# A change to a kernel

A Trainium2 kernel in Tile. Each change is traced through the code before it is run; then its result is given, and at the end why.

## The inputs

From the reference program:

~~~python
kernel_name = 'mk_conv_preact_d1_conv_nchw32_a35970'
def setup_inputs(seed: int = 0):
    np.random.seed(seed)
    _w = jnp.asarray
    def _rec_inputs():
        import jax
        import jax.numpy as jnp
        _gk = jax.random.key(seed)
        x = -0.0002928 + 1 * jax.random.normal(jax.random.fold_in(_gk, 1), (8, 32, 128, 128), jnp.float32)
        return x
    x = _rec_inputs()
    def _L0_conv_setup():
        import jax, jax.numpy as jnp
        import numpy as np
        key = jax.random.key(seed)
        k1, k2, k3 = jax.random.split(key, 3)
        x = jax.random.normal(k1, (8, 32, 128, 128), dtype=jnp.float32)
        weight = jax.random.normal(k2, (32, 32, 3, 3), dtype=jnp.float32)
        bias = jax.random.normal(k3, (32,), dtype=jnp.float32)
        return {'x': x, 'weight': weight, 'bias': bias, 'stride': 1, 'padding': 1}
    _L0_conv_all = _L0_conv_setup()
    _L0_conv_in = {k: v for k, v in _L0_conv_all.items() if k in ('weight', 'bias', )}
    del _L0_conv_all
    return {
        "x": x,
        "L0_conv_weight": _L0_conv_in["weight"],
        "L0_conv_bias": _L0_conv_in["bias"],
    }
~~~

## The kernel

This version passes the check below.

~~~python
import concourse.bass as bass
from concourse import mybir
F32 = mybir.dt.float32
AF = mybir.ActivationFunctionType
ALU = mybir.AluOpType
P = 128
EPS = 1e-5
FFT = 256
STATS = 8
BANK = 512
NSIGN = 8
LANDED = 16
class Queues:
    def __init__(self, nc):
        self.nc = nc
        self.names = {"pe": nc.tensor, "dve": nc.vector, "act": nc.scalar, "pool": nc.gpsimd, "sp": nc.sync}
        self.sems = {}
        self.done = {}
        self.seen = {name: {} for name in self.names}
        for name in self.names:
            if name != "sp":
                self.sems[name] = nc.alloc_semaphore(f"done_{name}")
                self.done[name] = 0
    def semaphore(self, name):
        self.sems[name] = self.nc.alloc_semaphore(name)
        self.done[name] = 0
    def _learn(self, name, token):
        for of, value in token.items():
            self.seen[name][of] = max(self.seen[name].get(of, 0), value)
    def __call__(self, name, emit, *needs, mark=False, adds=None):
        engine, seen = self.names[name], self.seen[name]
        waits = {}
        for token, of in needs:
            if seen.get(of, 0) < token[of]:
                waits[of] = max(waits.get(of, 0), token[of])
        for token, of in needs:
            self._learn(name, token)
        waits = list(waits.items())
        for of, value in waits[:-1]:
            engine.wait_ge(self.sems[of], value)
        op = emit(engine)
        if waits:
            of, value = waits[-1]
            op.wait_op(self.sems[of], value, "sem-ge")
        if adds is not None:
            of, by = adds, LANDED
        elif mark:
            of, by = name, 1
        else:
            return None
        op.then_inc(self.sems[of], by)
        self.done[of] += by
        return {**seen, of: self.done[of]}, of
def conv_preact_kernel(nc: bass.Bass, x: bass.AP, wb: bass.AP, out: bass.AP):
    NPAIR, _, _, H, W = x.shape
    B = 2 * NPAIR
    C = P // 4
    LO = (FFT - 2 * H) // 4 - 1
    N = H - LO
    ROWS = 11
    NCHUNK = N // ROWS
    NSTAT = H // STATS
    def sbuf(name, *shape):
        return nc.alloc_sbuf_tensor(name, list(shape), F32).ap()
    def psum(name, *shape):
        return nc.alloc_psum_tensor(name, list(shape), F32).ap()
    put = Queues(nc)
    pairs = [sbuf(f"x{pair}", P, 2, H, W) for pair in range(NPAIR)]
    xts = [pairs[img // 2][:, img % 2] for img in range(B)]
    wb_sb = sbuf("wb_sb", C, 9 * C + 4 * (1 + NSIGN))
    loaded = {}
    def load(to, of):
        name = f"load{len(put.sems)}"
        put.semaphore(name)
        return put("sp", lambda sp: sp.dma_start(to, of), adds=name)
    for img in range(2):
        loaded[img] = []
        for half in range(2):
            rows = slice(half * H // 2, (half + 1) * H // 2)
            loaded[img].append((rows.stop, load(xts[img][:, rows, :], x[0, :, img, rows, :])))
            if img == 0 and half == 0:
                weights_in = load(wb_sb, wb)
    for img in range(2):
        loaded[2 + img] = [(H, load(xts[2 + img], x[1, :, img]))]
    for pair in range(2, NPAIR):
        loaded[2 * pair] = loaded[2 * pair + 1] = [(H, load(pairs[pair], x[pair]))]
    def rows_in(img, last):
        return [token for k, (_, token) in enumerate(loaded[img]) if k == 0 or loaded[img][k - 1][0] < last]
    pair = sbuf("pair", P, P // 2, 2)
    w_sb = sbuf("w_sb", P, 4 * P)
    eps = sbuf("eps", P, 1)
    avg = sbuf("avg", P, P)
    warm = sbuf("warm", P, 1)
    pair_ok = put("pool", lambda e: e.memset(pair, 0.125), mark=True)
    for step, base in ((-1, 0), (1, 1)):
        pair_ok = put(
            "pool",
            lambda e: e.affine_select(
                out=pair, in_=pair, pattern=[[2 * step, P // 2], [0, 2]], base=base,
                channel_multiplier=-step, compare_op=ALU.is_ge, fill=0.0,
            ),
            pair_ok, mark=True,
        )
    w_zero = put("pool", lambda e: e.memset(w_sb, 0.0), mark=True)
    eps_ok = put("dve", lambda e: e.memset(eps, EPS * FFT * FFT), mark=True)
    pair2 = pair.rearrange("p a b -> p (a b)")
    sums = put(
        "dve", lambda e: e.tensor_add(avg[:, 0 : 2 * C], pair2[:, 0 : 2 * C], pair2[:, 2 * C : 4 * C]),
        pair_ok, mark=True,
    )
    sums = put(
        "dve", lambda e: e.tensor_add(avg[:, 2 * C : 3 * C], avg[:, 0:C], avg[:, C : 2 * C]), sums, mark=True
    )
    for k in (0, 1, 3):
        avg_ok = put(
            "dve", lambda e: e.tensor_copy(avg[:, k * C : (k + 1) * C], avg[:, 2 * C : 3 * C]), sums, mark=True
        )
    put("act", lambda e: e.activation(warm, eps, AF.Sqrt), eps_ok)
    bs_sb = sbuf("bs_sb", P, 1 + NSIGN)
    bias_sb, signs = bs_sb[:, 0:1], bs_sb[:, 1:]
    taps = wb_sb[:, 0 : 9 * C].rearrange("p (a b o) -> p a b o", a=3, b=3)
    w6 = w_sb.rearrange("p (dr dc r q o) -> p dr dc r q o", dr=2, dc=2, r=2, q=2)
    places = {
        0: ((0, slice(0, 1), slice(2, 3)), (1, slice(0, 2), slice(0, 2))),
        1: ((0, slice(0, 2), slice(1, 3)), (1, slice(1, 2), slice(0, 1))),
    }
    def spread(to, of):
        return put("act", lambda e: e.activation(to, of, AF.Identity), weights_in, w_zero, mark=True)
    for q in range(4):
        rin, cin = q // 2, q % 2
        to = slice(q * C, (q + 1) * C)
        of = 9 * C + q * (1 + NSIGN)
        bias_ok = spread(bs_sb[to, :], wb_sb[:, of : of + 1 + NSIGN])
        for dr, r, a in places[rin]:
            for dc, c, b in places[cin]:
                w_ok = spread(w6[to, dr, dc, r, c, :], taps[:, a, b, :])
    gs = [sbuf(f"g{k}", P, N, N) for k in range(2)]
    stats = [sbuf(f"stats{img}", P, NSTAT, 6) for img in range(B)]
    mvs = [sbuf(f"mv{k}", P, 2) for k in range(B)]
    terms = [sbuf(f"terms{k}", P, NSIGN + 1) for k in range(B)]
    squares = [sbuf(f"square{k}", P, NSIGN - 1) for k in range(B)]
    variances = [sbuf(f"var{k}", P, 2) for k in range(B)]
    stds = [sbuf(f"std{k}", P, 1) for k in range(B)]
    rstds = [sbuf(f"rstd{k}", P, 2) for k in range(B)]
    pss = [psum(f"ps{k}", P, NCHUNK, BANK) for k in range(2)]
    ps_ms = psum("ps_m", P, BANK)
    ps_w = psum("ps_w", P, BANK)
    stats_ok, terms_ok, group_ok, means_read, normal, conv_ok, biased, added = {}, {}, {}, {}, {}, {}, {}, {}
    warm_ok = None
    def take_stats(img):
        for s in range(NSTAT):
            stats_ok[img] = put(
                "dve",
                lambda e: e.bn_stats(
                    stats[img][:, s, :],
                    xts[img][:, STATS * s : STATS * (s + 1), :].rearrange("p h w -> p (h w)"),
                ),
                *rows_in(img, STATS * (s + 1)), mark=s == NSTAT - 1,
            )
    def aggregate(img):
        mv, t = mvs[img], terms[img]
        mv_ok = put(
            "dve", lambda e: e.bn_aggr(mv, stats[img].rearrange("p n s -> p (n s)")), stats_ok[img], mark=True
        )
        put("act", lambda e: e.activation(t[:, 0:NSIGN], signs, AF.Identity, scale=mv[:, 0:1]), mv_ok, bias_ok)
        terms_ok[img] = put(
            "act",
            lambda e: e.activation(t[:, NSIGN:], mv[:, 1:2], AF.Identity, bias=eps, scale=float(FFT * FFT)),
            mark=True,
        )
    def group(img):
        group_ok[img] = put(
            "pe",
            lambda e: e.matmul(ps_ms[:, 0 : NSIGN + 1], avg, terms[img], start=True, stop=True),
            terms_ok[img], avg_ok, *means_read.get(img - 1, ()), mark=True,
        )
    def normalize(img):
        xt, g, var, std, rstd = xts[img], gs[img % 2], variances[img], stds[img], rstds[img]
        square_ok = put(
            "act",
            lambda e: e.activation(squares[img], ps_ms[:, 1:NSIGN], AF.Square, accum_out=var[:, 0:1]),
            group_ok[img], mark=True,
        )
        copied = put(
            "dve", lambda e: e.tensor_copy(var[:, 1:2], ps_ms[:, NSIGN : NSIGN + 1]), square_ok, mark=True
        )
        std_ok = put(
            "act", lambda e: e.activation(std, var[:, 0:1], AF.Sqrt, bias=var[:, 1:2]), square_ok, copied, mark=True
        )
        rstd_ok = put("dve", lambda e: e.reciprocal(rstd[:, 0:1], std), std_ok, mark=True)
        shift_ok = put(
            "act",
            lambda e: e.activation(rstd[:, 1:2], ps_ms[:, 0:1], AF.Identity, scale=rstd[:, 0:1]),
            rstd_ok, mark=True,
        )
        means_read[img] = (copied, shift_ok)
        normal[img] = []
        for rows in (slice(0, ROWS + 1), slice(ROWS + 1, N)):
            normal[img].append(
                put(
                    "act",
                    lambda e: e.activation(
                        g[:, rows, :], xt[:, LO + rows.start : LO + rows.stop, LO:W], AF.Identity,
                        bias=rstd[:, 1:2], scale=rstd[:, 0:1],
                    ),
                    shift_ok, *rows_in(img, H), *conv_ok.get(img - 2, ()), mark=True,
                )
            )
    def add_bias(img):
        xt = xts[img]
        low = xt[:, N:H, :].rearrange("p h w -> p (h w)")
        right = xt[:, 0:N, N:W]
        free = [*normal[img]] + ([warm_ok] if img == 0 else [])
        biased[img] = [
            put("act", lambda e: e.activation(part, part, AF.Identity, bias=bias_sb), *free, mark=True)
            for part in (low, right)
        ]
    def multiply(img, n):
        g = gs[img % 2]
        ps = pss[img % 2][:, n, 0 : ROWS * N].rearrange("p (r w) -> p r w", w=N)
        for k in range(4):
            dr, dc = k // 2, k % 2
            rows = min(ROWS, N - dr - n * ROWS)
            top = n * ROWS + dr
            needs = [w_ok, normal[img][min(n, 1)]] + added.get(img - 2, [])
            ok = put(
                "pe",
                lambda e: e.matmul(
                    ps[:, 0:rows, 0 : N - dc], w_sb[:, k * P : (k + 1) * P],
                    g[:, top : top + rows, dc:N],
                    start=(k == 0), stop=(k == 3),
                ),
                *needs, mark=k == 3,
            )
        conv_ok[img] = [ok]
    def add(img, first, last):
        part = xts[img][:, first * ROWS : last * ROWS, 0:N].rearrange("p (n r) w -> p n r w", r=ROWS)
        ps = pss[img % 2][:, first:last, 0 : ROWS * N].rearrange("p n (r w) -> p n r w", w=N)
        ok = put(
            "dve",
            lambda e: e.scalar_tensor_tensor(part, in0=ps, scalar=bias_sb, in1=part, op0=ALU.add, op1=ALU.add),
            *conv_ok[img], bias_ok, mark=True,
        )
        added.setdefault(img, []).append(ok)
    put.semaphore("stored")
    def store(to, of, *needs):
        return put("sp", lambda sp: sp.dma_start(to, of), *needs, adds="stored")
    def finished(*imgs):
        return [token for img in imgs for token in (*biased[img], *added[img])]
    def keep_warm(first, times):
        piece = xts[0][:, first : first + STATS, :].rearrange("p h w -> p (h w)")
        for _ in range(times):
            ok = put(
                "pe", lambda e: e.matmul(ps_w, avg, piece, start=True, stop=True),
                avg_ok, *rows_in(0, H), mark=True,
            )
        return ok
    keep_warm(H // 2, 2)
    take_stats(0)
    aggregate(0)
    group(0)
    warm_ok = keep_warm(0, 1)
    normalize(0)
    add_bias(0)
    take_stats(1)
    for img in range(B):
        more = img + 1 < B
        multiply(img, 0)
        multiply(img, 1)
        if more:
            aggregate(img + 1)
        if img:
            add(img - 1, 0, NCHUNK)
            if img == 2 or img == 4:
                store(out[img // 2 - 1], pairs[img // 2 - 1], *finished(img - 2, img - 1))
            elif img > 4:
                store(out[(img - 1) // 2, :, (img - 1) % 2], xts[img - 1], *finished(img - 1))
        if more:
            group(img + 1)
            normalize(img + 1)
            add_bias(img + 1)
        multiply(img, 2)
        if img + 2 < B:
            take_stats(img + 2)
    xt, to = xts[B - 1], out[NPAIR - 1, :, 1]
    store(to[:, N:H, :], xt[:, N:H, :], biased[B - 1][0])
    add(B - 1, 0, 2)
    add(B - 1, 2, NCHUNK)
    stored = store(to[:, 0:N, :], xt[:, 0:N, :], biased[B - 1][1], *added[B - 1])
    seen = {**put.seen["sp"]}
    for of, value in stored[0].items():
        seen[of] = max(seen.get(of, 0), value)
    assert all(seen.get(of, 0) == done for of, done in put.done.items()), (seen, put.done)
    nc.sync.wait_ge(put.sems["stored"], put.done["stored"])
    numbers = sorted(sem.num for sem in put.sems.values())
    assert numbers == list(range(numbers[0], numbers[0] + len(numbers)))
    nc.sync.sem_clear(range(numbers[0], numbers[-1] + 1))
def kernel(x, L0_conv_weight, L0_conv_bias):
    import numpy as np
    import concourse.bacc as bacc
    from concourse.bass_utils import run_bass_kernel_spmd
    x = np.asarray(x)
    B, C, H, W = x.shape
    weight = np.asarray(L0_conv_weight)
    bits = [(-1.0) ** (np.arange(4 * C) // k % 2) for k in (2 * C, C, 1)]
    signs = -np.ones((4 * C, NSIGN), x.dtype)
    for k in range(1, NSIGN):
        signs[:, k] = FFT * np.prod([b for j, b in enumerate(bits) if k >> j & 1], axis=0)
    arrays = {
        "x_dram": np.ascontiguousarray(
            x.reshape(B // 2, 2, C, H // 2, 2, W // 2, 2).transpose(0, 4, 6, 2, 1, 3, 5)
        ).reshape(B // 2, 4 * C, 2, H // 2, W // 2),
        "wb_dram": np.concatenate(
            [
                weight.transpose(1, 2, 3, 0).reshape(C, 9 * C),
                np.concatenate(
                    [np.broadcast_to(np.asarray(L0_conv_bias).reshape(C, 1), (4, C, 1)),
                     signs.reshape(4, C, NSIGN)],
                    axis=2,
                ).transpose(1, 0, 2).reshape(C, 4 * (1 + NSIGN)),
            ],
            axis=1,
        ),
    }
    nc = bacc.Bacc("TRN2", target_bir_lowering=False, num_devices=1)
    args = [
        nc.dram_tensor(name, a.shape, mybir.dt.from_np(a.dtype), kind="ExternalInput").ap()
        for name, a in arrays.items()
    ]
    shape = arrays["x_dram"].shape
    args.append(nc.dram_tensor("out_dram", shape, F32, kind="ExternalOutput").ap())
    conv_preact_kernel(nc, *args)
    r = run_bass_kernel_spmd(nc, [arrays], core_ids=[0])
    out = np.asarray(r.results[0]["out_dram"]).reshape(B // 2, 2, 2, C, 2, H // 2, W // 2)
    return np.ascontiguousarray(out.transpose(0, 4, 3, 5, 1, 6, 2)).reshape(B, C, H, W)
~~~

## The check

Each version is built for the chip and then run in the instruction-level simulator with its race detector on. The run must end, and the outputs must be finite and agree with the reference within bounds. A version can fail by a data race, a semaphore race, a deadlock, NaN or inf, wrong values, a read of memory that it has not written, or a refusal by the build. The simulator fills memory that was never written with NaN and refuses most reads of bytes that still belong to an earlier tile. Tile gives a tile its slot at its first write; tiles of one tag take their slots in the order in which the code first writes them, while other ready work may be reordered; a deadlock over slots is found when the kernel is built. The race detector takes semaphore waits and drains, with what follows from them, as order. Queue order serves between TensorE's matmuls and transposes, except in the row-tile case below; on another engine it does not order a compute instruction's write after an earlier compute instruction's read, whatever the distance. It also counts as data races, when nothing orders them, two engines on one PSUM bank and 32-partition quadrant, reads included; two matmuls from different row tiles of one tiling mode into one bank and quadrant; and two Pool instructions in which different Q7 cores both read or both write the same 16 partitions, the cores being counted from each operand's start partition. A wait on an engine's compute instruction covers its earlier compute instructions. Most reads of SBUF or PSUM bytes last written under another tensor's name are refused, padding included.

## Change 1, to the kernel above

~~~diff
--- before.py
+++ after.py
@@ -6,9 +6,8 @@
 P = 128
 EPS = 1e-5
 FFT = 256
-STATS = 8
+FILL = 8
 BANK = 512
-NSIGN = 8
 LANDED = 16
 class Queues:
     def __init__(self, nc):
@@ -17,6 +16,7 @@
         self.sems = {}
         self.done = {}
         self.seen = {name: {} for name in self.names}
+        self.kept = None
         for name in self.names:
             if name != "sp":
                 self.sems[name] = nc.alloc_semaphore(f"done_{name}")
@@ -29,6 +29,14 @@
             self.seen[name][of] = max(self.seen[name].get(of, 0), value)
     def __call__(self, name, emit, *needs, mark=False, adds=None):
         engine, seen = self.names[name], self.seen[name]
+        if name == "pe" and self.kept is not None:
+            self.kept.append((emit, [(of, token[of]) for token, of in needs if seen.get(of, 0) < token[of]], mark))
+            for token, of in needs:
+                self._learn(name, token)
+            if not mark:
+                return None
+            self.done[name] += 1
+            return {**seen, name: self.done[name]}, name
         waits = {}
         for token, of in needs:
             if seen.get(of, 0) < token[of]:
@@ -51,6 +59,45 @@
         op.then_inc(self.sems[of], by)
         self.done[of] += by
         return {**seen, of: self.done[of]}, of
+    def emit_loop(self, times, steps):
+        kept, self.kept = self.kept, None
+        size = len(kept) // times
+        assert size * times == len(kept)
+        rounds = [kept[k * size : (k + 1) * size] for k in range(times)]
+        seen, plan = {}, []
+        for place in range(size):
+            waits = {}
+            for k in range(times):
+                assert rounds[k][place][2] == rounds[0][place][2]
+                for of, value in rounds[k][place][1]:
+                    value -= k * steps[of]
+                    if value > seen.get(of, 0):
+                        seen[of] = waits[of] = value
+            plan.append(waits)
+        for waits in plan:
+            for of, value in waits.items():
+                assert 0 < value and value + (times - 1) * steps[of] <= self.done[of], (of, value)
+        engine = self.names["pe"]
+        values, at = {}, {}
+        for of in steps:
+            first = next(plan[place][of] for place in range(size) if of in plan[place])
+            values[of] = engine.alloc_register(f"value_{of}")
+            at[of] = first
+            engine.reg_mov(values[of], at[of])
+        begin = dict(at)
+        with engine.Fori(0, times):
+            for place in range(size):
+                emit, _, mark = rounds[0][place]
+                for of, value in plan[place].items():
+                    if value != at[of]:
+                        engine.reg_add(values[of], values[of], value - at[of])
+                        at[of] = value
+                    engine.wait_ge(self.sems[of], values[of])
+                op = emit(engine)
+                if mark:
+                    op.then_inc(self.sems["pe"], 1)
+            for of in steps:
+                engine.reg_add(values[of], values[of], begin[of] + steps[of] - at[of])
 def conv_preact_kernel(nc: bass.Bass, x: bass.AP, wb: bass.AP, out: bass.AP):
     NPAIR, _, _, H, W = x.shape
     B = 2 * NPAIR
@@ -59,7 +106,6 @@
     N = H - LO
     ROWS = 11
     NCHUNK = N // ROWS
-    NSTAT = H // STATS
     def sbuf(name, *shape):
         return nc.alloc_sbuf_tensor(name, list(shape), F32).ap()
     def psum(name, *shape):
@@ -67,7 +113,7 @@
     put = Queues(nc)
     pairs = [sbuf(f"x{pair}", P, 2, H, W) for pair in range(NPAIR)]
     xts = [pairs[img // 2][:, img % 2] for img in range(B)]
-    wb_sb = sbuf("wb_sb", C, 9 * C + 4 * (1 + NSIGN))
+    wb_sb = sbuf("wb_sb", C, 2, 9 * C)
     loaded = {}
     def load(to, of):
         name = f"load{len(put.sems)}"
@@ -79,19 +125,23 @@
             rows = slice(half * H // 2, (half + 1) * H // 2)
             loaded[img].append((rows.stop, load(xts[img][:, rows, :], x[0, :, img, rows, :])))
             if img == 0 and half == 0:
-                weights_in = load(wb_sb, wb)
+                weights_in = load(wb_sb[:, :, 0 : 6 * C + 1], wb)
     for img in range(2):
         loaded[2 + img] = [(H, load(xts[2 + img], x[1, :, img]))]
     for pair in range(2, NPAIR):
         loaded[2 * pair] = loaded[2 * pair + 1] = [(H, load(pairs[pair], x[pair]))]
     def rows_in(img, last):
         return [token for k, (_, token) in enumerate(loaded[img]) if k == 0 or loaded[img][k - 1][0] < last]
+    NUMBERS = 8 * H * W
     pair = sbuf("pair", P, P // 2, 2)
     w_sb = sbuf("w_sb", P, 4 * P)
     eps = sbuf("eps", P, 1)
     avg = sbuf("avg", P, P)
     warm = sbuf("warm", P, 1)
-    pair_ok = put("pool", lambda e: e.memset(pair, 0.125), mark=True)
+    bias_sb = sbuf("bias_sb", P, 1)
+    pilots = [sbuf(f"pilot{k}", P, 1) for k in range(2)]
+    eps_ok = put("pool", lambda e: e.memset(eps, EPS * FFT * FFT), mark=True)
+    pair_ok = put("pool", lambda e: e.memset(pair, 1.0 / NUMBERS), mark=True)
     for step, base in ((-1, 0), (1, 1)):
         pair_ok = put(
             "pool",
@@ -101,101 +151,114 @@
             ),
             pair_ok, mark=True,
         )
-    w_zero = put("pool", lambda e: e.memset(w_sb, 0.0), mark=True)
-    eps_ok = put("dve", lambda e: e.memset(eps, EPS * FFT * FFT), mark=True)
     pair2 = pair.rearrange("p a b -> p (a b)")
     sums = put(
-        "dve", lambda e: e.tensor_add(avg[:, 0 : 2 * C], pair2[:, 0 : 2 * C], pair2[:, 2 * C : 4 * C]),
+        "pool", lambda e: e.tensor_add(avg[:, 0 : 2 * C], pair2[:, 0 : 2 * C], pair2[:, 2 * C : 4 * C]),
         pair_ok, mark=True,
     )
     sums = put(
-        "dve", lambda e: e.tensor_add(avg[:, 2 * C : 3 * C], avg[:, 0:C], avg[:, C : 2 * C]), sums, mark=True
+        "pool", lambda e: e.tensor_add(avg[:, 2 * C : 3 * C], avg[:, 0:C], avg[:, C : 2 * C]), sums, mark=True
     )
     for k in (0, 1, 3):
         avg_ok = put(
-            "dve", lambda e: e.tensor_copy(avg[:, k * C : (k + 1) * C], avg[:, 2 * C : 3 * C]), sums, mark=True
-        )
+            "pool", lambda e: e.tensor_copy(avg[:, k * C : (k + 1) * C], avg[:, 2 * C : 3 * C]), sums, mark=True
+        )
+    none_ok = put("pool", lambda e: e.memset(wb_sb[:, 0, 6 * C + 1 :], 0.0), mark=True)
     put("act", lambda e: e.activation(warm, eps, AF.Sqrt), eps_ok)
-    bs_sb = sbuf("bs_sb", P, 1 + NSIGN)
-    bias_sb, signs = bs_sb[:, 0:1], bs_sb[:, 1:]
-    taps = wb_sb[:, 0 : 9 * C].rearrange("p (a b o) -> p a b o", a=3, b=3)
-    w6 = w_sb.rearrange("p (dr dc r q o) -> p dr dc r q o", dr=2, dc=2, r=2, q=2)
-    places = {
-        0: ((0, slice(0, 1), slice(2, 3)), (1, slice(0, 2), slice(0, 2))),
-        1: ((0, slice(0, 2), slice(1, 3)), (1, slice(1, 2), slice(0, 1))),
-    }
-    def spread(to, of):
-        return put("act", lambda e: e.activation(to, of, AF.Identity), weights_in, w_zero, mark=True)
-    for q in range(4):
-        rin, cin = q // 2, q % 2
-        to = slice(q * C, (q + 1) * C)
-        of = 9 * C + q * (1 + NSIGN)
-        bias_ok = spread(bs_sb[to, :], wb_sb[:, of : of + 1 + NSIGN])
-        for dr, r, a in places[rin]:
-            for dc, c, b in places[cin]:
-                w_ok = spread(w6[to, dr, dc, r, c, :], taps[:, a, b, :])
     gs = [sbuf(f"g{k}", P, N, N) for k in range(2)]
-    stats = [sbuf(f"stats{img}", P, NSTAT, 6) for img in range(B)]
-    mvs = [sbuf(f"mv{k}", P, 2) for k in range(B)]
-    terms = [sbuf(f"terms{k}", P, NSIGN + 1) for k in range(B)]
-    squares = [sbuf(f"square{k}", P, NSIGN - 1) for k in range(B)]
-    variances = [sbuf(f"var{k}", P, 2) for k in range(B)]
-    stds = [sbuf(f"std{k}", P, 1) for k in range(B)]
-    rstds = [sbuf(f"rstd{k}", P, 2) for k in range(B)]
+    sums = [sbuf(f"sums{k}", P, 2, 2) for k in range(2)]
+    unused = sbuf("unused", P, H * W)
+    origins = [sbuf(f"origin{img}", P, 1) for img in range(B)]
+    squares = [sbuf(f"square{img}", P, 1) for img in range(B)]
+    variances = [sbuf(f"var{img}", P, 1) for img in range(B)]
+    stds = [sbuf(f"std{img}", P, 1) for img in range(B)]
+    rstds = [sbuf(f"rstd{img}", P, 2) for img in range(B)]
     pss = [psum(f"ps{k}", P, NCHUNK, BANK) for k in range(2)]
     ps_ms = psum("ps_m", P, BANK)
     ps_w = psum("ps_w", P, BANK)
-    stats_ok, terms_ok, group_ok, means_read, normal, conv_ok, biased, added = {}, {}, {}, {}, {}, {}, {}, {}
-    warm_ok = None
-    def take_stats(img):
-        for s in range(NSTAT):
-            stats_ok[img] = put(
-                "dve",
-                lambda e: e.bn_stats(
-                    stats[img][:, s, :],
-                    xts[img][:, STATS * s : STATS * (s + 1), :].rearrange("p h w -> p (h w)"),
-                ),
-                *rows_in(img, STATS * (s + 1)), mark=s == NSTAT - 1,
-            )
-    def aggregate(img):
-        mv, t = mvs[img], terms[img]
-        mv_ok = put(
-            "dve", lambda e: e.bn_aggr(mv, stats[img].rearrange("p n s -> p (n s)")), stats_ok[img], mark=True
-        )
-        put("act", lambda e: e.activation(t[:, 0:NSIGN], signs, AF.Identity, scale=mv[:, 0:1]), mv_ok, bias_ok)
-        terms_ok[img] = put(
+    first_ok, pilot_ok, origin_ok, sums_ok, group_ok, means_read = {}, {}, {}, {}, {}, {}
+    normal, conv_ok, biased, added = {}, {}, {}, {}
+    def take_first(img, *needs):
+        first_ok[img] = put(
+            "pool", lambda e: e.tensor_copy(pilots[img % 2], xts[img][:, 0, 0:1]),
+            *rows_in(img, 1), *needs, *([pilot_ok[img - 2]] if img > 1 else []), mark=True,
+        )
+    def pilot(img):
+        pilot_ok[img] = put(
+            "pe", lambda e: e.matmul(ps_w[:, 0:1], avg, pilots[img % 2], start=True, stop=True),
+            first_ok[img], avg_ok, *([origin_ok[img - 1]] if img else []), mark=True,
+        )
+    def parts(img):
+        return [slice(0, H // 2), slice(H // 2, H)] if img == 0 else [slice(0, H)]
+    def sum_up(img):
+        sums_ok.setdefault(img, [])
+        for k, rows in enumerate(parts(img)):
+            piece = xts[img][:, rows, :].rearrange("p h w -> p (h w)")
+            sums_ok[img].append(
+                put(
+                    "dve",
+                    lambda e: e.tensor_reduce(sums[img % 2][:, k, 0:1], piece, mybir.AxisListType.X, ALU.add),
+                    *rows_in(img, rows.stop), *([group_ok[img - 2]] if img > 1 else []), mark=True,
+                )
+            )
+    def pilot_back(img):
+        origin_ok[img] = put(
             "act",
-            lambda e: e.activation(t[:, NSIGN:], mv[:, 1:2], AF.Identity, bias=eps, scale=float(FFT * FFT)),
-            mark=True,
-        )
+            lambda e: e.activation(origins[img], ps_w[:, 0:1], AF.Identity, scale=-float(NUMBERS // 8)),
+            pilot_ok[img], mark=True,
+        )
+    def sum_squares(img):
+        sums_ok.setdefault(img, [])
+        for k, rows in enumerate(parts(img)):
+            piece = xts[img][:, rows, :].rearrange("p h w -> p (h w)")
+            sums_ok[img].append(
+                put(
+                    "act",
+                    lambda e: e.activation(
+                        unused[:, rows.start * W : rows.stop * W], piece, AF.Square, bias=origins[img],
+                        accum_out=sums[img % 2][:, k, 1:2],
+                    ),
+                    origin_ok[img], *rows_in(img, rows.stop), *([group_ok[img - 2]] if img > 1 else []), mark=True,
+                )
+            )
     def group(img):
-        group_ok[img] = put(
-            "pe",
-            lambda e: e.matmul(ps_ms[:, 0 : NSIGN + 1], avg, terms[img], start=True, stop=True),
-            terms_ok[img], avg_ok, *means_read.get(img - 1, ()), mark=True,
-        )
-    def normalize(img):
-        xt, g, var, std, rstd = xts[img], gs[img % 2], variances[img], stds[img], rstds[img]
+        last = len(parts(img)) - 1
+        for k in range(last + 1):
+            group_ok[img] = put(
+                "pe",
+                lambda e, k=k: e.matmul(ps_ms[:, 0:2], avg, sums[img % 2][:, k, :], start=(k == 0), stop=(k == last)),
+                *sums_ok[img], avg_ok, *means_read.get(img - 1, ()), mark=k == last,
+            )
+    def take_std(img, between=lambda: None):
         square_ok = put(
             "act",
-            lambda e: e.activation(squares[img], ps_ms[:, 1:NSIGN], AF.Square, accum_out=var[:, 0:1]),
-            group_ok[img], mark=True,
-        )
-        copied = put(
-            "dve", lambda e: e.tensor_copy(var[:, 1:2], ps_ms[:, NSIGN : NSIGN + 1]), square_ok, mark=True
-        )
+            lambda e: e.activation(squares[img], ps_ms[:, 0:1], AF.Square, bias=origins[img]),
+            group_ok[img], origin_ok[img], mark=True,
+        )
+        var_ok = put(
+            "dve",
+            lambda e: e.tensor_scalar(variances[img], ps_ms[:, 1:2], squares[img], None, op0=ALU.subtract),
+            square_ok, mark=True,
+        )
+        between()
         std_ok = put(
-            "act", lambda e: e.activation(std, var[:, 0:1], AF.Sqrt, bias=var[:, 1:2]), square_ok, copied, mark=True
-        )
-        rstd_ok = put("dve", lambda e: e.reciprocal(rstd[:, 0:1], std), std_ok, mark=True)
+            "act",
+            lambda e: e.activation(stds[img], variances[img], AF.Sqrt, bias=eps, scale=float(FFT * FFT)),
+            var_ok, mark=True,
+        )
+        rstd_ok = put("dve", lambda e: e.reciprocal(rstds[img][:, 0:1], stds[img]), std_ok, mark=True)
         shift_ok = put(
-            "act",
-            lambda e: e.activation(rstd[:, 1:2], ps_ms[:, 0:1], AF.Identity, scale=rstd[:, 0:1]),
+            "dve",
+            lambda e: e.tensor_scalar(
+                rstds[img][:, 1:2], ps_ms[:, 0:1], rstds[img][:, 0:1], -1.0, op0=ALU.mult, op1=ALU.mult
+            ),
             rstd_ok, mark=True,
         )
-        means_read[img] = (copied, shift_ok)
+        means_read[img] = (shift_ok,)
+    def normalize(img):
+        xt, g, rstd = xts[img], gs[img % 2], rstds[img]
         normal[img] = []
-        for rows in (slice(0, ROWS + 1), slice(ROWS + 1, N)):
+        for rows in (slice(0, ROWS + 1), slice(ROWS + 1, N)) if img == 0 else (slice(0, N),):
             normal[img].append(
                 put(
                     "act",
@@ -203,16 +266,16 @@
                         g[:, rows, :], xt[:, LO + rows.start : LO + rows.stop, LO:W], AF.Identity,
                         bias=rstd[:, 1:2], scale=rstd[:, 0:1],
                     ),
-                    shift_ok, *rows_in(img, H), *conv_ok.get(img - 2, ()), mark=True,
+                    *means_read[img], *rows_in(img, H), *conv_ok.get(img - 2, ()), mark=True,
                 )
             )
     def add_bias(img):
         xt = xts[img]
         low = xt[:, N:H, :].rearrange("p h w -> p (h w)")
         right = xt[:, 0:N, N:W]
-        free = [*normal[img]] + ([warm_ok] if img == 0 else [])
+        free = [*normal[img], *sums_ok[img], bias_ok] + ([warm_ok] if img == 0 else [])
         biased[img] = [
-            put("act", lambda e: e.activation(part, part, AF.Identity, bias=bias_sb), *free, mark=True)
+            put("pool", lambda e: e.tensor_scalar(part, part, bias_sb, None, op0=ALU.add), *free, mark=True)
             for part in (low, right)
         ]
     def multiply(img, n):
@@ -222,10 +285,10 @@
             dr, dc = k // 2, k % 2
             rows = min(ROWS, N - dr - n * ROWS)
             top = n * ROWS + dr
-            needs = [w_ok, normal[img][min(n, 1)]] + added.get(img - 2, [])
+            needs = [normal[img][min(n, len(normal[img]) - 1)]] + added.get(img - 2, [])
             ok = put(
                 "pe",
-                lambda e: e.matmul(
+                lambda e, k=k, dc=dc, rows=rows, top=top: e.matmul(
                     ps[:, 0:rows, 0 : N - dc], w_sb[:, k * P : (k + 1) * P],
                     g[:, top : top + rows, dc:N],
                     start=(k == 0), stop=(k == 3),
@@ -247,41 +310,75 @@
         return put("sp", lambda sp: sp.dma_start(to, of), *needs, adds="stored")
     def finished(*imgs):
         return [token for img in imgs for token in (*biased[img], *added[img])]
-    def keep_warm(first, times):
-        piece = xts[0][:, first : first + STATS, :].rearrange("p h w -> p (h w)")
+    def keep_warm(first, times, *needs):
+        piece = xts[0][:, first : first + FILL, :].rearrange("p h w -> p (h w)")
         for _ in range(times):
             ok = put(
                 "pe", lambda e: e.matmul(ps_w, avg, piece, start=True, stop=True),
-                avg_ok, *rows_in(0, H), mark=True,
+                *rows_in(0, H), *needs, mark=True,
             )
         return ok
-    keep_warm(H // 2, 2)
-    take_stats(0)
-    aggregate(0)
+    take_first(0)
+    pilot(0)
+    pilot_back(0)
+    keep_warm(H // 2, 2, origin_ok[0])
+    sum_up(0)
+    sum_squares(0)
+    taps = wb_sb.rearrange("p t k -> p (t k)")[:, 0 : 15 * C].rearrange("p (a b o) -> p a b o", a=5, b=3)
+    w5 = w_sb.rearrange("p (dr dc r k) -> p dr dc r k", dr=2, dc=2, r=2)
+    places = {
+        0: ((0, slice(0, 1), slice(2, 3)), (1, slice(0, 2), slice(0, 2))),
+        1: ((0, slice(0, 2), slice(1, 3)), (1, slice(1, 2), slice(0, 1))),
+    }
+    w_zero = put("pool", lambda e: e.memset(w_sb, 0.0), mark=True)
+    for q in range(4):
+        rin, cin = q // 2, q % 2
+        to = slice(q * C, (q + 1) * C)
+        bias_ok = put("pool", lambda e: e.tensor_copy(bias_sb[to, :], wb_sb[:, 1, 6 * C : 6 * C + 1]), weights_in, mark=True)
+        for dc, c, b in places[cin]:
+            w_ok = put(
+                "pool",
+                lambda e: e.tensor_copy(
+                    w5[to, :, dc, :, c.start * C : c.stop * C],
+                    taps[:, 1 - rin : 5 - rin, b, :].rearrange("p (dr r) b o -> p dr r (b o)", dr=2),
+                ),
+                w_zero, none_ok, weights_in, mark=True,
+            )
+    take_first(1, w_ok)
     group(0)
-    warm_ok = keep_warm(0, 1)
+    warm_ok = keep_warm(0, 1, w_ok)
+    pilot(1)
+    take_std(0)
     normalize(0)
     add_bias(0)
-    take_stats(1)
+    pilot_back(1)
+    sum_squares(1)
+    sum_up(1)
+    put.kept = []
     for img in range(B):
         more = img + 1 < B
+        if img + 2 == B:
+            put.emit_loop(NPAIR - 1, {"act": 2 * 5, "dve": 2 * 5, "pool": 2 * 3})
         multiply(img, 0)
         multiply(img, 1)
-        if more:
-            aggregate(img + 1)
         if img:
             add(img - 1, 0, NCHUNK)
             if img == 2 or img == 4:
                 store(out[img // 2 - 1], pairs[img // 2 - 1], *finished(img - 2, img - 1))
             elif img > 4:
                 store(out[(img - 1) // 2, :, (img - 1) % 2], xts[img - 1], *finished(img - 1))
+        if img + 2 < B:
+            take_first(img + 2)
+            pilot(img + 2)
         if more:
             group(img + 1)
+            take_std(img + 1, (lambda: pilot_back(img + 2)) if img + 2 < B else (lambda: None))
             normalize(img + 1)
             add_bias(img + 1)
         multiply(img, 2)
         if img + 2 < B:
-            take_stats(img + 2)
+            sum_squares(img + 2)
+            sum_up(img + 2)
     xt, to = xts[B - 1], out[NPAIR - 1, :, 1]
     store(to[:, N:H, :], xt[:, N:H, :], biased[B - 1][0])
     add(B - 1, 0, 2)
@@ -302,24 +399,16 @@
     x = np.asarray(x)
     B, C, H, W = x.shape
     weight = np.asarray(L0_conv_weight)
-    bits = [(-1.0) ** (np.arange(4 * C) // k % 2) for k in (2 * C, C, 1)]
-    signs = -np.ones((4 * C, NSIGN), x.dtype)
-    for k in range(1, NSIGN):
-        signs[:, k] = FFT * np.prod([b for j, b in enumerate(bits) if k >> j & 1], axis=0)
     arrays = {
         "x_dram": np.ascontiguousarray(
             x.reshape(B // 2, 2, C, H // 2, 2, W // 2, 2).transpose(0, 4, 6, 2, 1, 3, 5)
         ).reshape(B // 2, 4 * C, 2, H // 2, W // 2),
         "wb_dram": np.concatenate(
             [
-                weight.transpose(1, 2, 3, 0).reshape(C, 9 * C),
-                np.concatenate(
-                    [np.broadcast_to(np.asarray(L0_conv_bias).reshape(C, 1), (4, C, 1)),
-                     signs.reshape(4, C, NSIGN)],
-                    axis=2,
-                ).transpose(1, 0, 2).reshape(C, 4 * (1 + NSIGN)),
+                weight.transpose(1, 2, 3, 0)[:, [1, 2, 0, 1]].reshape(C, 2, 6 * C),
+                np.stack([np.zeros_like(np.asarray(L0_conv_bias)), np.asarray(L0_conv_bias)], axis=1).reshape(C, 2, 1),
             ],
-            axis=1,
+            axis=2,
         ),
     }
     nc = bacc.Bacc("TRN2", target_bir_lowering=False, num_devices=1)
~~~

### Trace

1. Hunks, with H=W=64, B=8, C=32, LO=31, N=33, NCHUNK=3.
- Constants: `STATS` becomes `FILL`; `NSIGN` goes.
- `Queues`: PE instructions are kept and replayed by `emit_loop` with register waits on `act`, `dve`, `pool`.
- `wb_sb` is [32,2,288]; the load fills columns 0:193.
- Setup moves to Pool; new `bias_sb`, `pilots`, `none_ok`; the ACT `spread` goes.
- `bn_stats` is replaced by pilot, sums and squares: `sums`, `unused`, `origins`, `ps_w`, `ps_ms`.
- `normalize` is one piece for img>0; `add_bias` moves to Pool; `multiply` drops `w_ok`.
- Schedule: Pool copies build `w_sb`; images 0 to 5 loop on PE.
- Host: tap rows [1,2,0,1] plus a zero/bias column.

2. Weight layout. A flat row of `wb_sb` holds 0:96 a1, 96:192 a2, 192 the loaded zero, 193:288 the `none_ok` memset, 288:384 a0, 384:480 a1, 480 the bias. `taps` (0:480) is [a1,a2,0,a0,a1], every element written. For rin=0, `taps[:,1:5]` gives (dr0: a2,0; dr1: a0,a1). For rin=1, `taps[:,0:4]` gives (dr0: a1,a2; dr1: 0,a0). Both equal the old `places` table. The bias is read at `wb_sb[:, 1, 192]`. The memset and the DMA touch disjoint bytes.

3. Q7 cores. Do copies into partitions 32q clash with full-width writes? Counted from the start partition, cores 0 and 1 write each quadrant, while `w_zero` used cores 2 to 7 on quadrants 1 to 3. The q=0 bias copy has the same cores as the memset. The first weight copy waits on `w_zero` (pool 12), which covers all earlier Pool work, before any q=1 write. Reads of `wb_sb` always start at partition 0. The next full-width write is `take_first(1, w_ok)`, which waits on pool 24. The Trainium skill, GPSIMD Engine Reference, states that consecutive Pool instructions are no barrier between cores; these two waits supply it. Whether the builder accepts a Pool copy between quadrants is decided by lines not printed.

4. Arithmetic. `avg` holds 1/32768 over a group of 8 partitions of 4096 values. The pilot times -4096 gives origin = -o, with o the mean of 8 first elements. `group` gives the mean m and E[(x-o)²]; `squares` is (m-o)², so the difference is the variance. The square root of 65536·var + `eps` and the shift -m·rstd match the earlier formulas. In the passing code `accum_out` wrote into fresh `var` memory and gave finite results, so it overwrites, and reuse of `sums[img % 2]` carries nothing over.

5. Semaphore values.
- act: pilot_back(0)=1, squares(0)=2,3, square=4, std=5, normal(0)=6,7, pilot_back(1)=8, squares(1)=9. At image i: pilot_back(i+2)=11+5i, normal(i+1)=13+5i, squares(i+2)=14+5i; 39 at the emit.
- dve: sums(0)=1,2, shift(0)=5, sum(1)=6. At image i: add(i-1)=6+5i for i≥1, shift(i+1)=9+5i, sum(i+2)=10+5i; 35 at the emit.
- pool: first(0)=11, w_zero=12, copies 13 to 24, first(1)=25, add_bias 26,27, first(i+2)=28+3i; 45 at the emit.
The steps 10, 10, 6 per pair agree with these counts.

6. Loop plan. Each image keeps 4+4+1+1+4=14 instructions, 84 in all, size 28, with equal marks. No kept need names a load or `pe` semaphore. Normalised waits:
- place 0: act 6 (round 0), 18-10=8; dve 11-10=1.
- place 8: pool 28.
- place 9: act 9; dve 6 (round 0), 15-10=5.
- place 14: act 13; dve 16-10=6, already covered.
- place 22: pool 31. Place 23: act 14, dve 10.
The asserts hold: 34≤39, 30≤35, 43≤45. The closing adds are 4, 1, 3, which bring the registers to 18, 11, 34.

7. Do the raised waits deadlock? Place 0 of round 0 waits on act 8, `pilot_back(1)`, whose `pilot(1)` precedes the loop. Place 9 of round 1 waits on dve 16, `add(1)`, instead of 15; `add(1)` needs `multiply(1,2)`, the end of round 0. Round 2 waits on dve 26, `add(3)`, which needs the end of round 1. DVE 17 waits on group(3), which follows, so no cycle forms. Every real wait is at least the recorded one, so tokens carrying PE's `seen` stay true.

8. Replayed operands. Round 0's lambdas use `pss`, `gs`, `pilots` and `sums` by parity only. `group(img + 1)` has one part for every image ≥1, `k`, `dc`, `rows`, `top` are bound as defaults, and `ps`, `g` close over their own call. `Fori` and the register form of `wait_ge` are not printed, and the Trainium skill does not say how they lower.

9. PSUM takes 3+3+1+1=8 banks. `ps_w`: pilot(0), ACT read, `keep_warm(H // 2, 2, origin_ok[0])`, pilot(1), and each later pilot needs `origin_ok[img - 1]`. In round 1, pilot(4) needs act 16 and place 0 has waited on 18. `ps_ms`: the ACT square, then the DVE variance behind `square_ok`, then the DVE shift; the next `group` needs that shift. group(3) needs dve 14 and waits on 16. ACT and DVE never share the bank unordered. The two matmuls of group(0) are adjacent, with `start` on the first only.

10. SBUF reuse.
- `pilots`: rewritten behind `pilot_ok[img - 2]`.
- `sums`: both writers wait on `group_ok[img - 2]`, and columns 0 and 1 are disjoint.
- `unused`: `origin_ok[img]` is an ACT mark later than the previous squares, so the rewrite is ordered.
- `g`: behind `conv_ok.get(img - 2)`.
- `add_bias`: waits on `normal`, `sums_ok`, `bias_ok`, and `warm_ok` for image 0's rows 0:8.
- `add` overwrites `xts[img][:, 0, 0]` and rows that `sum_up` read on the same engine. It waits on `conv_ok`, and PE earlier waited on `first_ok` and `sums_ok`, so those reads are complete.

11. Removed waits. `multiply` lost `w_ok`; `keep_warm(0, 1, w_ok)` makes PE wait on pool 24 before the loop. `keep_warm` lost `avg_ok`; pilot(0) already waited on pool 11. `eps` is read by ACT after the `warm` wait on `eps_ok`. In `avg`, the copy into columns 0:32 waits on `sums`, after their reader.

12. Tail and space. Images 6 and 7 use direct waits after the loop. The last store needs `biased[7][1]` (final pool, carrying final act and the loads) and `added[7]` (final dve and pe), so the closing assert holds. SBUF is 128 KiB of images, 16 KiB `unused` and about 14 KiB more, near 158 KiB of 208.

13. Weighing. The printed lines show no unordered access, no unwritten read, no cycle, and the arithmetic is unchanged. The riskiest new access is the looped PE write to `pss` against the DVE `add` two images back; the planned waits dve 11, 16, 21, 26 close it. The remaining doubt lies in the unprinted builder handling of the single-engine loop and the Pool copies across quadrants. The version should pass.

Verdict before the run: it passes the check (chance of passing: 76 in 100).

### Result

The version passed the check. It also gave the right result on a Trainium2 chip.

## Why change 1 passed

A near version failed with a data race:

~~~text
RaceCondition: Serialization hazard (Pool instruction with Q7 core 0 writing SBUF partitions 32-47 then Pool instruction with Q7 core 2 writing SBUF partitions 32-47): the earlier instruction is Pool instruction #23 and engine Pool is only synchronized with Pool instructions through #17 when the current instruction issues; two Q7 cores both reading, or both writing, the same 16 SBUF partitions at the same time can corrupt data and hang the Pool engine (seen on trn2 hardware). Make the Pool engine wait for the earlier instruction's completion before it issues the current one.
Earlier instruction:
[cut]
~~~

From that version to this one:

~~~diff
--- before.py
+++ after.py
@@ -179,8 +179,8 @@
     first_ok, pilot_ok, origin_ok, sums_ok, group_ok, means_read = {}, {}, {}, {}, {}, {}
     normal, conv_ok, biased, added = {}, {}, {}, {}
-    def take_first(img):
+    def take_first(img, *needs):
         first_ok[img] = put(
             "pool", lambda e: e.tensor_copy(pilots[img % 2], xts[img][:, 0, 0:1]),
-            *rows_in(img, 1), *([pilot_ok[img - 2]] if img > 1 else []), mark=True,
+            *rows_in(img, 1), *needs, *([pilot_ok[img - 2]] if img > 1 else []), mark=True,
         )
     def pilot(img):
@@ -345,5 +345,5 @@
                 w_zero, none_ok, weights_in, mark=True,
             )
-    take_first(1)
+    take_first(1, w_ok)
     group(0)
     warm_ok = keep_warm(0, 1, w_ok)
~~~

The change moves the `spread` copies from ACT to Pool, so Pool now writes single quadrants, `bias_sb[to, :]` and `w5[to, ...]`. The deciding rule comes from the check and the message: two different Q7 cores must not write the same 16 partitions unordered, even in different tensors. With cores counted from the start partition, the q=1 copies use core 0 on partitions 32-47, and the full-width write of `pilots[1]` uses core 2 there.

In the near version `take_first(1)` waited only on `rows_in(1, 1)`, and Pool's last wait on itself was `w_zero` (pool 12). The last q=1 copy is pool 18, six later, as #23 is six after #17. The pair is that copy and `take_first(1)`: it is the only full-width Pool write between the copies and Pool's next wait on itself, as `add_bias(0)` waits on `bias_ok` (pool 22). `take_first(1, w_ok)` waits on pool 24, which covers copies 13 to 24. Before the copies, the first weight copy's wait on `w_zero` does the same job.

The Trainium skill, GPSIMD Engine Reference, states that consecutive Pool instructions do not order the cores. The earlier kernel escaped because ACT did these copies. The near version on a chip: not run.

The trace in hindsight. Step 3 decided it, naming `take_first(1, w_ok)` and its wait on pool 24, the line the near version lacked. Step 13 ranked the looped `pss` write as the riskiest access; the recorded failure lies in the Pool writes of step 3.

Steps 3 and 8 rested on unprinted builder lines: the Pool copy between quadrants, `Fori`, and the register form of `wait_ge`. Step 4 inferred from the earlier kernel that `accum_out` overwrites. The pass and the right result on the chip settle all of these for this kernel.

To carry over. When copies into a partition range that does not start at 0 move to Pool, check the full-width Pool writes just before and just after them, in any tensor. Each side needs a wait by Pool that covers the earlier writes, or an explicit drain of Pool between them.
